# A change to a kernel

A Trainium2 kernel in raw Bass. Each change is traced through the code before it is run; then its result is given, and at the end why.

## The inputs

The reference program's inputs, by name, type and shape:

~~~text
x: float32 [6250, 128]
src: int32 [100000]
dst: int32 [100000]
edge_type_4: int32 [100000]
L0_gnn_W1l: float32 [128, 128]
L0_gnn_b1: float32 [128]
L0_gnn_W1r: float32 [128, 128]
L0_gnn_W2l: float32 [128, 128]
L0_gnn_b2: float32 [128]
L0_gnn_W2r: float32 [128, 128]
L1_gnn_W: float32 [128, 512]
L1_gnn_att_src: float32 [4, 128]
L1_gnn_att_dst: float32 [4, 128]
L1_gnn_bias: float32 [128]
L1_gnn_bn1_w: float32 [128]
L1_gnn_bn1_b: float32 [128]
L1_gnn_W1: float32 [128, 512]
L1_gnn_b1: float32 [512]
L1_gnn_W2: float32 [512, 128]
L1_gnn_b2: float32 [128]
L1_gnn_bn2_w: float32 [128]
L1_gnn_bn2_b: float32 [128]
L2_gnn_W_src: float32 [128, 128]
L2_gnn_W_dst: float32 [128, 128]
L2_gnn_att_src: float32 [2, 64]
L2_gnn_att_dst: float32 [2, 64]
L2_gnn_bias: float32 [128]
L2_gnn_prelu_w: float32 [128]
L3_gnn_weight: float32 [5, 128, 128]
L3_gnn_bias: float32 [5, 128]
~~~

## The kernel

This version passes the check below. Parts that the changes do not touch are left out, as marked.

~~~python
import numpy as np
import concourse.bass as bass
from concourse import mybir
from contextlib import ExitStack
F32 = mybir.dt.float32
BF16 = mybir.dt.bfloat16
I32 = mybir.dt.int32
ALU = mybir.AluOpType
ACT = mybir.ActivationFunctionType
AX = mybir.AxisListType
P = 128
N, D, E = 6250, 128, 100000
NT = -(-N // P)
NP = NT * P
NG = 7
NL = N - (NT - 1) * P
TQ = 7
EC = TQ * P
ER = -(-E // EC)
EP = ER * EC
ET = EP // P
CT = 4
CE = CT * P
# ... lines 24 to 26 left out
H1, H2, R = 4, 2, 4
# ... lines 28 to 32 left out
class Chain:
    def __init__(self, sem):
        self.sem, self.n = sem, 0
    def __call__(self, engine, ins):
        self.n += 1
        ins.then_inc(self.sem, 1)
        engine.wait_ge(self.sem, self.n)
class Count:
    def __init__(self, sem, ahead=0):
        self.sem, self.base, self.ahead = sem, 0, ahead
    def past(self, n):
        return n + (self.base + self.ahead)
    def by_last_lap(self, n):
        return n + self.base
class GroupChain:
    def __init__(self, count, wait_apart):
        self.count, self.wait_apart, self.per = count, wait_apart, 0
    def of(self, engine, i, per):
        self.per, at = per, 0
        def step(ins, apart=False):
            nonlocal at
            at += 1
            assert at <= per
            ins.then_inc(self.count.sem, 1)
            if apart:
                self.wait_apart(engine, self.count.sem, self.count.past(i * per + at))
            else:
                engine.wait_ge(self.count.sem, self.count.past(i * per + at))
# ... lines 61 to 63 left out
def build(nc, a, out):
    assert NT % NG == 0 and ET % CT == 0 and CHUNKS % NB == 0
    groups = NT // NG
    with ExitStack() as ctx:
        def sb(name, shape, dt=F32):
            return ctx.enter_context(nc.sbuf_tensor(name, shape, dt))
        def count(name, ahead=0):
            return Count(ctx.enter_context(nc.semaphore(name)), ahead)
# ... lines 72 to 78 left out
        start2_rows = dram("start2_rows", [EP, H2])
# ... lines 80 to 85 left out
        arena = sb("arena", [P, 14336])
        g = arena[:, 0:NT * D].rearrange("p (j d) -> p j d", d=D)
        g2 = arena[:, NT * D:2 * NT * D].rearrange("p (j d) -> p j d", d=D)
        weighted = sb("weighted", [P, 2, CT, H1 * P])
        weighted_flat = weighted[:, :, :, :].rearrange("p b t n -> p (b t n)")
# ... lines 91 to 100 left out
        keep = sb("keep", [ER, EC])
# ... lines 102 to 108 left out
        mask = sb("mask", [P, NB, CE], BF16)
        scan_t = sb("scan_t", [P, 2, CE])
        out_rows = sb("out_rows", [P, 2, CE + CT * H1])
        nodeval = sb("nodeval", [P, NT, 2 * H1])
# ... lines 113 to 118 left out
        before = sb("before", [NT, NT])
# ... lines 120 to 130 left out
        sc2 = sb("sc2", [P, 2 * H2])
# ... lines 132 to 139 left out
        pa, pb, pc, pd = [ctx.enter_context(nc.psum_tensor(n, [P, 2 * CE], F32)) for n in ("pa", "pb", "pc", "pd")]
        step = Chain(ctx.enter_context(nc.semaphore("vector_step")))
# ... lines 142 to 161 left out
        chunk_weighted = count("chunk_weighted")
        counted = count("counted", 1)
        chunk_turned = count("chunk_turned", NB)
        chunk_scanned = count("chunk_scanned", NB)
        chunk_back = count("chunk_back", 2)
        chunk_copied = count("chunk_copied", 2)
        written = [count(f"written{b}", 16) for b in range(2)]
        mask_loaded = [count(f"mask_loaded{c}") for c in range(NB)]
# ... lines 170 to 177 stand in the diff
        tile_out = count("tile_out", 2)
        tile_stored = [count(f"tile_stored{b}", 16) for b in range(2)]
        ff_up = count("ff_up", 1)
        ff_hidden = count("ff_hidden", 2)
        ff_down = count("ff_down", 1)
        ff_kept = count("ff_kept", 1)
        def wait_apart(engine, sem, value):
            engine.wait_ge(sem, value)
            engine.sem_inc(passed, 1)
        front_step = GroupChain(count("front_step"), wait_apart)
        post_step = GroupChain(count("post_step"), wait_apart)
        dst_i = arena[0:ER, 0:EC].bitcast(I32)
        src_i = arena[0:ER, EC:2 * EC].bitcast(I32)
        rel_i = arena[0:ER, 2 * EC:3 * EC].bitcast(I32)
        dst_f = arena[0:ER, 3 * EC:4 * EC]
        src_f = arena[0:ER, 4 * EC:5 * EC]
        tmp_f = arena[0:ER, 5 * EC:6 * EC]
        tmp_i = arena[0:ER, 6 * EC:7 * EC].bitcast(I32)
        prev_i = arena[0:ER, 7 * EC:7 * EC + 1].bitcast(I32)
        next_i = arena[0:ER, 7 * EC + 1:7 * EC + 2].bitcast(I32)
        prev_f = arena[0:ER, 7 * EC + 2:7 * EC + 3]
        next_f = arena[0:ER, 7 * EC + 3:7 * EC + 4]
        at = 7 * EC + 8
        def take(n):
            nonlocal at
            at += n
            return arena[:, at - n:at]
# ... lines 205 to 216 left out
        with nc.Block() as block:
            @block.vector
            def _(dve):
# ... lines 220 to 233 left out
                v.memset(out_rows[:, 0, :], 0.0).then_inc(cleared.sem, 1)
# ... lines 235 to 249 left out
            def _(pe):
                for c in (counted, ff_up, picked, masked, summed, chunk_turned, chunk_back, group_turned, group_product, ff_down):
                    pe.sem_inc(c.sem, c.ahead)
            @block.scalar
            def _(act):
                for c in (hot_made, chunk_scanned, chunk_copied, *written, tile_out, group_kept, *tile_stored, ff_hidden, ff_kept):
                    act.sem_inc(c.sem, c.ahead)
            @block.sync
            def _(sp):
                loads = 0
                def load(to, of, **single):
                    nonlocal loads
                    loads += 1
                    sp.dma_start(to, of, **single).then_inc(loaded.sem, 16)
                few = {"allow_slow_non_contiguous": True}
                sp.wait_ge(cleared.sem, 1)
                for to, name in ((dst_i, "dst"), (src_i, "src"), (rel_i, "edge_type_4")):
                    load(to[0:ERF, :], a[name][0:ERF * EC].rearrange("(q f) -> q f", f=EC))
                    load(to[ERF:ERF + 1, 0:TAIL], a[name][ERF * EC:E].rearrange("(q f) -> q f", q=1))
# ... lines 269 to 290 left out
                load(scan_rows[EP:EP + P, :], out_rows[:, 0, 0:D])
                load(scan1_rows[EP:EP + P, 0:D], out_rows[:, 0, 0:D])
# ... lines 293 to 309 left out
        with nc.Block() as block:
            @block.vector
            def _(dve):
# ... lines 313 to 326 left out
                v.tensor_tensor(keep[:, 1:EC], dst_f[:, 1:EC], dst_f[:, 0:EC - 1], ALU.is_equal)
                v.tensor_tensor(keep[:, 0:1], dst_f[:, 0:1], prev_f, ALU.is_equal)
                v.tensor_tensor(notlast[:, 0:EC - 1], dst_f[:, 0:EC - 1], dst_f[:, 1:EC], ALU.is_equal)
                step(dve, v.tensor_tensor(notlast[:, EC - 1:EC], dst_f[:, EC - 1:EC], next_f, ALU.is_equal))
                v.tensor_scalar(cut[:, :], keep[:, :], -1.0, BIG, ALU.add, ALU.mult)
                v.tensor_scalar(last[:, :], notlast[:, :], -1.0, 1.0, ALU.mult, ALU.add)
                v.tensor_copy(keep16[0:ER, :], keep[:, :])
# ... lines 334 to 394 left out
        def edge_pass(table, width, idx, mask_row, op0, op1, mode="plain"):
# ... lines 396 to 406 left out
            with nc.Block() as block:
# ... lines 408 to 418 left out
                def _(sp):
                    with sp.Fori(0, ITERS) as i:
                        for c in range(NB):
                            k = i * NB + c
                            sp.wait_ge(chunk_scanned.sem, chunk_scanned.by_last_lap(k + 1))
# ... lines 424 to 426 left out
                def _(dve):
                    v = nc.vector
                    def weigh(i, c):
# ... lines 430 to 432 left out
                        dve.wait_ge(chunk_turned.sem, chunk_turned.by_last_lap(k + NB - 1))
                        if mode == "count":
                            hot_hi, hot_lo = hot(b)
                            v.tensor_tensor(hot_hi, pd[:, 0:64].unsqueeze(1).broadcast_to([P, CT, 64]),
                                            hi_t[:, bass.ds(k * CT, CT)].unsqueeze(2).broadcast_to([P, CT, 64]), ALU.is_equal)
                            v.tensor_tensor(hot_lo, pd[:, 0:P].unsqueeze(1).broadcast_to([P, CT, P]),
                                            lo_t[:, bass.ds(k * CT, CT)].unsqueeze(2).broadcast_to([P, CT, P]), ALU.is_equal
                                            ).then_inc(chunk_weighted.sem, 1)
                        elif mode == "heads":
                            for t in range(CT):
                                ins = v.tensor_tensor(
                                    weighted[:, b, t, :].rearrange("p (h n) -> p h n", n=P),
                                    pd[:, 0:P].unsqueeze(1).broadcast_to([P, H1, P]),
                                    alpha_flat[:, bass.ds((k * CT + t) * H1, H1)].unsqueeze(2).broadcast_to([P, H1, P]), ALU.mult)
                            ins.then_inc(chunk_weighted.sem, 1)
                        else:
                            dve.wait_ge(gathered[c % NB].sem, gathered[c % NB].past((i + c // NB + 1) * 16 * CT))
                            half = D // H2
                            n = (c % NB) * CT * width
                            v.tensor_tensor(
                                weighted[:, b, :, 0:D].rearrange("p t (h n) -> p t h n", n=half),
                                arena[:, n:n + CT * width].rearrange("p (t h n) -> p t h n", h=H2, n=half),
                                alpha[:, bass.ds(k * CT, CT), 0:H2].unsqueeze(3).broadcast_to([P, CT, H2, half]), ALU.mult
                            ).then_inc(chunk_weighted.sem, 1)
                    def scan(i, c, more):
# ... lines 458 to 461 left out
                        if mode == "count":
                            dve.wait_ge(counted.sem, counted.past(k))
                            v.tensor_tensor(counts[:, :], counts[:, :], pc[0:64, b * CE:b * CE + P], ALU.add
                                            ).then_inc(counted.sem, 1)
                        dve.wait_ge(mask_loaded[c].sem, mask_loaded[c].past((i + 1) * 16))
                        dve.wait_ge(chunk_back.sem, chunk_back.by_last_lap(k + 1))
                        dve.wait_ge(chunk_scanned.sem, chunk_scanned.past(k))
                        v.tensor_tensor_scan(scan_t[:, b, :], mask[:, c, :], pa[:, b * CE:(b + 1) * CE],
                                             scan_t[:, 1 - b, CE - 1:CE], op0, op1).then_inc(chunk_scanned.sem, 1)
                    laps(dve, lambda: weigh(0, 0), scan)
                @block.tensor
                def _(pe):
                    def turn(i, c):
                        k, b, s = i * NB + c, c % 2, c % NB
                        if mode != "plain":
                            pe.wait_ge(chunk_weighted.sem, chunk_weighted.past(k + 1))
                        if mode != "halves":
                            pe.wait_ge(gathered[s].sem, gathered[s].past((i + c // NB + 1) * 16 * CT))
                        pe.wait_ge(chunk_scanned.sem, chunk_scanned.past(k - 1))
                        if mode == "count":
                            hot_hi, hot_lo = hot(b)
                            for t in range(CT):
                                nc.tensor.matmul(pc[0:64, b * CE:b * CE + P], hot_hi[:, t, :], hot_lo[:, t, :],
                                                 start=(t == 0), stop=(t == CT - 1))
                        for t in range(CT):
                            to = pa[:, b * CE + t * P:b * CE + (t + 1) * P]
                            if mode == "heads":
                                for hd in range(H1):
                                    ins = nc.tensor.matmul(to, rows(s, t)[:, hd * D:(hd + 1) * D],
                                                           weighted[:, b, t, hd * P:(hd + 1) * P],
                                                           start=(hd == 0), stop=(hd == H1 - 1))
                            elif mode == "halves":
                                ins = nc.tensor.transpose(to, weighted[:, b, t, 0:D], ident[:, :])
                            else:
                                ins = nc.tensor.transpose(to, rows(s, t), ident[:, :])
                        ins.then_inc(chunk_turned.sem, 1)
                    def back(i, c, more):
                        if more:
                            turn(i, c + 1)
                        k, b = i * NB + c, c % 2
                        pe.wait_ge(chunk_scanned.sem, chunk_scanned.past(k + 1))
                        pe.wait_ge(chunk_copied.sem, chunk_copied.by_last_lap(k + 1))
                        for t in range(CT):
                            ins = nc.tensor.transpose(pb[:, b * CE + t * P:b * CE + (t + 1) * P],
                                                      scan_t[:, b, t * P:(t + 1) * P], ident[:, :])
                        ins.then_inc(chunk_back.sem, 1)
                    laps(pe, lambda: turn(0, 0), back)
                @block.scalar
                def _(act):
                    def stage_numbers(k, c):
                        nc.scalar.copy(slot[:, c, :], idx[:, bass.ds(k * CT, CT)]).then_inc(idx_staged.sem, 1)
                    for c in range(NB):
                        stage_numbers(c, c)
                    with act.Fori(0, ITERS) as i:
                        for c in range(NB):
                            k, b = i * NB + c, c % 2
                            act.wait_ge(chunk_back.sem, chunk_back.past(k + 1))
                            act.wait_ge(written[b].sem, written[b].by_last_lap((i * 2 + c // 2 + 1) * 16))
                            ins = nc.scalar.copy(written_rows(b)[:, :, 0:D],
                                                 pb[:, b * CE:(b + 1) * CE].rearrange("p (t d) -> p t d", d=D))
                            if beside:
                                ins = nc.scalar.copy(written_rows(b)[:, :, D:D + beside], own_t[:, bass.ds(k * CT, CT), :])
                            ins.then_inc(chunk_copied.sem, 1)
                            act.wait_ge(chunk_copied.sem, chunk_copied.past(k + 1))
                            act.dma_start(target[bass.ds(k * CE, CE), :].rearrange("(t p) d -> p t d", p=P), written_rows(b)
# ... lines 527 to 541 left out
        def gather_results(pool, to, table, width):
# ... lines 543 to 545 left out
            for i in range(groups):
                for j in range(i * NG, (i + 1) * NG):
                    nc.gpsimd.indirect_dma_start(out=to[:, j, 0:width], out_offset=None, in_=table[:, :],
                                                 in_offset=bass.IndirectOffsetOnAxis(ap=last_idx[:, j:j + 1], axis=0)
# ... lines 550 to 581 left out
        def store_rows(table, rows):
            with nc.Block() as block:
                @block.sync
                def _(sp):
                    sp.dma_start(table.rearrange("(j p) d -> p j d", p=P), rows).then_inc(stored.sem, 16)
                    sp.wait_ge(stored.sem, stored.past(16))
            stored.base += 16
        def stage(s):
# ... lines 590 to 597 stand in the diff
                    def _(pool):
# ... lines 599 to 675 stand in the diff
                        n, rows = by_tile[2:]
                        with sp.Fori(0, groups) as i:
                            for t in range(NG):
                                b = t % 2
                                sp.wait_ge(tile_out.sem, tile_out.past(i * NG + t + 1))
                                to = rows(i * NG + t)
                                sp.dma_start(to, out_rows[:, b, 0:n] if len(to.shape) == 2 else
                                             out_rows[:, b, 0:n].rearrange("p (r d) -> p r d", d=D)
                                             ).then_inc(tile_stored[b].sem, 16)
                        for b in range(2):
                            sp.wait_ge(tile_stored[b].sem, tile_stored[b].past(16 * (4 - b) * groups))
                    if store is not None:
                        store(sp)
            group_staged.base += ns * groups
            for c in (group_turned, group_lhs, group_product, group_kept):
                c.base += groups
            if by_tile is not None:
                tile_product.base += NT
                tile_out.base += NT
                for b in range(2):
# ... lines 696 to 701 stand in the diff
            return t.unsqueeze(2).broadcast_to([P, NG, D])
        def group_across(t):
            return t.unsqueeze(1).broadcast_to([P, NG, D])
        def as_tiles(t):
            return t.rearrange("p (t d) -> p t d", d=D)
        LN_STEPS = 6
        def layernorm_group(dve, step, i, x_i, outs):
            v = nc.vector
# ... lines 710 to 715 stand in the diff
            v.tensor_scalar(var, var, 1.0 / D, LN_EPS, ALU.mult, ALU.add).then_inc(to_scalar.sem, 1)
            dve.wait_ge(to_vector.sem, to_vector.past(i + 1))
            step(v.reciprocal(mu, var))
            dve.wait_ge(group_turned.sem, group_turned.by_last_lap(i + 1))
            for to in outs:
                ins = v.scalar_tensor_tensor(out=to, in0=as_tiles(T1), scalar=0.0, in1=group_wide(mu), op0=ALU.max, op1=ALU.mult)
            ins.then_inc(group_staged.sem, 1)
        def deviations(act, i):
            act.wait_ge(to_scalar.sem, to_scalar.past(i + 1))
            nc.scalar.activation(ln_stat[:, 1, :], ln_stat[:, 1, :], ACT.Sqrt).then_inc(to_vector.sem, 1)
        def feed_forward():
            hidden = [arena[:, NT * D + k * NG * P:NT * D + (k + 1) * NG * P] for k in range(FF // P)]
            nk = FF // P
            ups = (pb, pd)
            with nc.Block() as block:
                @block.gpsimd
                def _(pool):
                    with pool.Fori(0, groups) as i:
                        wait_apart(pool, group_turned.sem, group_turned.by_last_lap(i + 1))
                        nc.gpsimd.tensor_copy(stage(0).rearrange("p (t d) -> p t d", d=D), h[:, bass.ds(i * NG, NG), :]
                                              ).then_inc(group_staged.sem, 1)
                @block.tensor
                def _(pe):
                    with pe.Fori(0, groups) as i:
                        pe.wait_ge(group_staged.sem, group_staged.past(i + 1))
# ... lines 741 to 743 left out
                        pe.wait_ge(group_lhs.sem, group_lhs.past(i + 1))
                        for k in range(nk):
                            pe.wait_ge(ff_hidden.sem, ff_hidden.by_last_lap(i * nk + k + 1))
                            for lo, hi in ((0, CE), (CE, NG * P)):
                                ins = nc.tensor.matmul(ups[k % 2][:, lo:hi], ff1[:, k * P:(k + 1) * P], lhs(0)[:, lo:hi],
# ... lines 749 to 751 left out
                        pe.wait_ge(ff_kept.sem, ff_kept.by_last_lap(i + 1))
                        for t in range(NG):
                            for k in range(nk):
                                ins = nc.tensor.matmul(pc[:, t * P:(t + 1) * P], hidden[k][:, t * P:(t + 1) * P], ff2[:, k, :],
# ... lines 756 to 758 left out
                def _(act):
                    with act.Fori(0, groups) as i:
                        for k in range(nk):
                            act.wait_ge(ff_down.sem, ff_down.by_last_lap(i + 1))
                            act.wait_ge(ff_up.sem, ff_up.past(i * nk + k + 1))
                            nc.scalar.activation(hidden[k], ups[k % 2][:, 0:NG * P], ACT.Relu, bias=ff1_b[:, k:k + 1]
                                                 ).then_inc(ff_hidden.sem, 1)
                @block.vector
                def _(dve):
                    with dve.Fori(0, groups) as i:
                        dve.wait_ge(ff_up.sem, ff_up.past(i * nk))
                        dve.wait_ge(group_turned.sem, group_turned.past(i + 1))
                        nc.vector.tensor_copy(lhs(0), pa[:, 0:NG * P]).then_inc(group_lhs.sem, 1)
                        dve.wait_ge(ff_down.sem, ff_down.past(i + 1))
                        nc.vector.tensor_copy(g[:, bass.ds(i * NG, NG), :], pc[:, 0:NG * P].rearrange("p (t d) -> p t d", d=D)
                                              ).then_inc(ff_kept.sem, 1)
            group_staged.base += groups
            group_turned.base += groups
            group_lhs.base += groups
# ... lines 778 to 781 left out
        def column_sums(rows):
            four = NT - 1 - (NT - 1) % 4
            assert four == NT - 1
            with nc.Block() as block:
                @block.tensor
                def _(pe):
                    nc.tensor.matmul(pa[:, 0:4 * D], ones[:, :], rows[:, 0:4, :].rearrange("p j d -> p (j d)"), start=True, stop=False)
                    with pe.Fori(1, NT // 4) as j:
                        nc.tensor.matmul(pa[:, 0:4 * D], ones[:, :], rows[:, bass.ds(j * 4, 4), :].rearrange("p j d -> p (j d)"),
# ... lines 791 to 819 left out
        EA = weighted_flat[0:ER, 0:H1 * EC].rearrange("q (h f) -> q h f", f=EC)
        FROM_DST = arena[0:ER, 0:2 * H1 * EC].rearrange("q (h f) -> q h f", f=EC)
        START = arena[0:ER, 2 * H1 * EC:4 * H1 * EC]
        M = arena[0:ER, 2 * H1 * EC:3 * H1 * EC].rearrange("q (h f) -> q h f", f=EC)
        own_t = arena[:, 8192:8192 + ET * H1].rearrange("p (t h) -> p t h", h=H1)
        DEN = arena[0:ER, 3 * H1 * EC:4 * H1 * EC].rearrange("q (h f) -> q h f", f=EC)
        def segment_scan(n, to, of, kind):
            with_, flag, op0, op1, start = {"sum": (keep, 0, ALU.mult, ALU.add, 0.0),
# ... lines 828 to 833 left out
            with nc.Block() as block:
                @block.vector
                def _(dve):
                    v = nc.vector
                    for k in range(n):
                        step(dve, v.tensor_tensor_scan(to(k)[:, way], with_[:, way], of(k)[:, way], start, op0, op1))
                        v.tensor_copy(ends[:, 0, k:k + 1], to(k)[:, end:end + 1])
# ... lines 841 to 846 left out
                    step(dve, v.tensor_copy(carry[:, 0:n], pb[0:ER, 0:n]))
                    for k in range(n):
                        v.tensor_tensor_scan(to(k)[:, way], with_[:, way], of(k)[:, way], carry[:, k:k + 1], op0, op1)
                @block.tensor
                def _(pe):
# ... lines 852 to 854 left out
                    nc.tensor.transpose(pb[0:ER, 0:P], ends_row[:, out_of[0]:out_of[1]], ident[:, :]).then_inc(turned.sem, 1)
            ends_ready.base += 2
            turned.base += 2
        def look_up_scores(heads, start_rows, width):
            hots = weighted_flat[:, 0:2 * CE].bitcast(BF16).rearrange("p (b a n) -> p b a n", b=2, a=2)
            hot_hi = weighted_flat[:, 2 * CE:2 * CE + 2 * CT * HI].rearrange("p (b t j) -> p b t j", b=2, t=CT)
            left = weighted_flat[:, 3 * CE:5 * CE].rearrange("p (b n) -> p b n", b=2)
            hi_i = weighted_flat[:, 5 * CE:5 * CE + ET].bitcast(I32)
            hi = out_rows[:, :, :].rearrange("p b n -> p (b n)")[:, 0:ET]
            ways = heads * HI
            picks = [(pa, pb)[c // 2][:, c % 2 * CE:c % 2 * CE + CT * ways] for c in range(NB)]
            with nc.Block() as block:
                @block.vector
                def _(dve):
                    v = nc.vector
                    v.memset(arena[:, 0:EP * width // P], 0.0).then_inc(cleared.sem, 1)
# ... lines 871 to 878 left out
                    def make_hot(i, c):
                        k, b, s = i * NB + c, c % 2, c % NB
                        dve.wait_ge(mask_loaded[s].sem, mask_loaded[s].past((i + c // NB + 1) * 16))
                        dve.wait_ge(picked.sem, picked.by_last_lap(k + 1))
# ... lines 883 to 891 left out
                    def begin():
                        make_hot(0, 0)
                        make_mask(0, 0)
                    def leave_one(i, c, more):
# ... lines 896 to 899 left out
                        dve.wait_ge(summed.sem, summed.by_last_lap(k + 1))
                        dve.wait_ge(picked.sem, picked.past(k + 1))
                        kept = left[:, b, 0:CT * ways]
# ... lines 903 to 909 left out
                        v.tensor_reduce(alpha[:, bass.ds(k * CT, CT), 0:heads],
                                        kept.rearrange("p (t h j) -> p t h j", h=heads, j=HI), AX.X, ALU.add
                                        ).then_inc(summed.sem, 1)
                    laps(dve, begin, leave_one)
                @block.tensor
                def _(pe):
                    with pe.Fori(0, ITERS) as i:
                        for c in range(NB):
                            k, b = i * NB + c, c % 2
                            pe.wait_ge(hot_made.sem, hot_made.past(k + 1))
                            pe.wait_ge(masked.sem, masked.by_last_lap(k + 1))
# ... lines 921 to 929 left out
                def _(pool):
                    pool.wait_ge(stored.sem, stored.past(16))
                    for j in range(NT):
                        nc.gpsimd.indirect_dma_start(out=start_rows[:, :],
                                                     out_offset=bass.IndirectOffsetOnAxis(ap=start_idx[:, j:j + 1], axis=0),
# ... lines 935 to 938 left out
                def _(sp):
                    sp.wait_ge(cleared.sem, cleared.past(1))
                    sp.dma_start(start_rows.rearrange("(p e) w -> p (e w)", p=P), arena[:, 0:EP * width // P]).then_inc(stored.sem, 16)
                    with sp.Fori(0, ITERS) as i:
                        for c in range(NB):
                            k = i * NB + c
                            sp.wait_ge(hot_made.sem, hot_made.by_last_lap(k + 1))
                            sp.dma_start(mask[:, c, :], lo_row[0:1, bass.ds(k * CE, CE)].broadcast_to([P, CE])
# ... lines 947 to 959 left out
        def attention(heads, start_rows, with_self):
# ... lines 961 to 1015 left out
            turns = [(EA[:, hd, :], alpha[:, :, hd]) for hd in range(heads)]
            if with_self:
                turns += [(FROM_DST[:, heads + hd, :], own_t[:, :, hd]) for hd in range(heads)]
            with nc.Block() as block:
                @block.tensor
                def _(pe):
                    for k, (row, _) in enumerate(turns):
                        if k >= 2:
                            pe.wait_ge(ends_ready.sem, ends_ready.past(k - 1))
                        for f in range(TQ):
                            ins = nc.tensor.transpose((pa, pb)[k % 2][:, f * P:f * P + ER], row[:, f * P:(f + 1) * P],
# ... lines 1027 to 1029 left out
                def _(dve):
                    for k, (_, tiles) in enumerate(turns):
                        dve.wait_ge(turned.sem, turned.past(k + 1))
                        nc.vector.tensor_copy(tiles.rearrange("p (q f) -> p f q", f=TQ),
                                              (pa, pb)[k % 2][:, 0:TQ * P].rearrange("p (f q) -> p f q", q=P)[:, :, 0:ER]
                                              ).then_inc(ends_ready.sem, 1)
            turned.base += len(turns)
            ends_ready.base += len(turns)
        def scores_to_rows(heads):
            with nc.Block() as block:
                @block.tensor
                def _(pe):
                    for hd in range(heads):
# ... lines 1043 to 1045 left out
                        for f in range(TQ):
                            ins = nc.tensor.transpose((pa, pb)[hd % 2][0:ER, f * P:(f + 1) * P], tiles[:, f, :], ident[:, :])
                        ins.then_inc(turned.sem, 1)
                @block.vector
                def _(dve):
                    for hd in range(heads):
                        dve.wait_ge(turned.sem, turned.past(hd + 1))
                        nc.vector.tensor_copy(EA[:, hd, :], (pa, pb)[hd % 2][0:ER, 0:EC]).then_inc(ends_ready.sem, 1)
            turned.base += heads
# ... lines 1055 to 1060 stand in the diff
        cum = arena[0:NT, 0:P]
        firsts = arena[0:NT, 2 * P:3 * P]
        has = arena[0:NT, 3 * P:4 * P]
        total = arena[0:NT, 4 * P:4 * P + 1]
        offset = arena[0:NT, 4 * P + 1:4 * P + 2]
        with nc.Block() as block:
            @block.vector
            def _(dve):
# ... lines 1069 to 1085 left out
                v.tensor_copy(last_idx[:, :], pb[:, 0:NT])
                v.tensor_copy(start_idx[:, :], pb[:, P:P + NT])
                v.reciprocal(rcount[:, :], pb[:, 2 * P:2 * P + NT])
            @block.tensor
            def _(pe):
# ... lines 1091 to 1093 left out
                for k, t in enumerate((cum, firsts, has)):
                    ins = nc.tensor.transpose(pb[:, k * P:k * P + NT], t, ident[0:NT, 0:NT])
# ... lines 1096 to 1098 left out
        def sage(layer):
            final = layer == 1
            def front(dve, i):
                dve.wait_ge(group_here.sem, group_here.past(i + 1))
                dve.wait_ge(group_turned.sem, group_turned.by_last_lap(i + 1))
                nc.vector.tensor_tensor(as_tiles(stage(0)), middle(g, i), group_wide(rcount[:, bass.ds(i * NG, NG)]), ALU.mult
                                        ).then_inc(group_staged.sem, 1)
            def scalar_front(act, i):
# ... lines 1107 to 1117 stand in the diff
                if not final:
                    ins.then_inc(group_kept.sem, 1)
                    return
                step(ins)
                top = ln_stat[:, 0, :]
                step(v.tensor_reduce(top, as_tiles(T3), AX.X, ALU.max))
                v.tensor_tensor(as_tiles(T3), as_tiles(T3), group_wide(top), ALU.subtract).then_inc(to_scalar.sem, 1)
                dve.wait_ge(to_scalar.sem, to_scalar.past(i * n_s + 2))
# ... lines 1126 to 1135 stand in the diff
            def store(sp):
                with sp.Fori(0, groups) as i:
                    sp.wait_ge(group_kept.sem, group_kept.past(i + 1))
                    sp.dma_start(h_tab[bass.ds(i * NG * P, NG * P), :].rearrange("(j p) d -> p j d", p=P), middle(h, i)
                                 ).then_inc(stored.sem, 16)
                sp.wait_ge(stored.sem, stored.past(16 * groups))
            project(2, front, None, ([w0[:, 2 * layer, :], w0[:, 2 * layer + 1, :]], bias_sum[:, layer * D:(layer + 1) * D], D),
                    post, scalar_front=scalar_front, scalar_post=scalar_post,
                    gathers=lambda pool: gather_results(pool, g, scan_rows, D), store=None if final else store)
            post_step.done(groups)
            to_scalar.base += n_s * groups
            to_vector.base += n_v * groups
# ... lines 1148 to 1150 left out
        edge_pass(h_tab, D, src_idx, keep_row, ALU.mult, ALU.add)
        sage(1)
        def front(dve, i):
            step = front_step.of(dve, i, 1 + LN_STEPS)
            x_i = middle(x, i)
            dve.wait_ge(sums_ready.sem, sums_ready.past(1))
            step(nc.vector.tensor_tensor(x_i, x_i, group_wide(stat[:, 0, bass.ds(i * NG, NG)]), ALU.subtract), apart=True)
# ... lines 1158 to 1165 stand in the diff
        sums_ready.base += 1
        front_step.done(groups)
        to_scalar.base += groups
        to_vector.base += groups
        with nc.Block() as block:
            @block.vector
            def _(dve):
                v = nc.vector
                s_src, s_dst = nodeval[:, :, 0:H1], nodeval[:, :, H1:2 * H1]
# ... lines 1175 to 1185 left out
        sums = arena[:, 0:NT * DH].rearrange("p (j d) -> p j d", d=DH)
        own_rows = [arena[:, NT * DH + b * NG * H1 * D:NT * DH + (b + 1) * NG * H1 * D].rearrange("p (t n) -> p t n", t=NG)
                    for b in range(2)]
        with nc.Block() as block:
# ... lines 1190 to 1193 left out
            def _(sp):
                for i in range(groups):
                    b = i % 2
                    if i >= 2:
                        sp.wait_ge(group_kept.sem, group_kept.past(i - 1))
# ... lines 1199 to 1201 left out
            def _(dve):
                v = nc.vector
                def add_own(i, b, lap):
# ... lines 1205 to 1207 left out
                    for hd in range(H1):
                        for t in range(NG):
                            j = bass.ds(i * NG + t, 1)
# ... lines 1211 to 1215 left out
                    h_i = middle(h, i)
                    step(v.scalar_tensor_tensor(out=h_i, in0=sums[:, bass.ds(i * NG, NG), 0:D], scalar=1.0 / H1, in1=h_i,
                                                     op0=ALU.mult, op1=ALU.add))
                    v.tensor_tensor(h_i, h_i, group_across(vec["L1_gnn_bias"][:, :]), ALU.add).then_inc(group_kept.sem, 1)
                with dve.Fori(0, groups // 2) as lap:
# ... lines 1221 to 1228 left out
        group_kept.base += groups
# ... lines 1230 to 1240 left out
                nc.vector.tensor_tensor(g, g, h[:, :, :], ALU.add)
        batchnorm(g, vec["L1_gnn_bn2_w"][:, :])
        def front(dve, i):
            step = front_step.of(dve, i, 3 + LN_STEPS)
            v = nc.vector
            g_i, x_i = middle(g2, i), middle(x, i)
            step(v.tensor_tensor(g_i, g_i, group_across(mean[:, :]), ALU.mult))
# ... lines 1248 to 1255 stand in the diff
        front_step.done(groups)
        to_scalar.base += groups
        to_vector.base += groups
        with nc.Block() as block:
            @block.vector
            def _(dve):
                nc.vector.tensor_copy(startval[:, :, 0:H2], nodeval[:, :, H2:2 * H2])
        attention(H2, start2_rows, False)
        edge_pass(h_tab, D, src_idx, keep_row, ALU.mult, ALU.add, "halves")
        def front(dve, i):
            step = front_step.of(dve, i, 4 + LN_STEPS)
            v = nc.vector
            g_i, x_i = middle(g, i), middle(x, i)
            dve.wait_ge(group_here.sem, group_here.past(i + 1))
            step(v.tensor_tensor(g_i, g_i, group_across(vec["L2_gnn_bias"][:, :]), ALU.add))
            step(v.scalar_tensor_tensor(out=as_tiles(T1), in0=g_i, scalar=0.0, in1=group_across(vec["L2_gnn_prelu_w"][:, :]),
                                             op0=ALU.min, op1=ALU.mult))
# ... lines 1273 to 1280 stand in the diff
                gathers=lambda pool: gather_results(pool, g, scan_rows, D))
        front_step.done(groups)
        to_scalar.base += groups
        to_vector.base += groups
        edge_pass(y_tab, D, y_idx, cut_row, ALU.add, ALU.max)
        with nc.Block() as block:
            @block.gpsimd
# ... lines 1288 to 1290 left out
            def _(dve):
                with dve.Fori(0, groups) as i:
                    dve.wait_ge(group_here.sem, group_here.past(i + 1))
                    nc.vector.tensor_tensor(middle(x, i), middle(x, i), middle(g, i), ALU.add).then_inc(group_kept.sem, 1)
            @block.sync
            def _(sp):
                for i in range(groups):
                    sp.wait_ge(group_kept.sem, group_kept.past(i + 1))
# ... lines 1299 to 1319 left out
~~~

## The check

Each version is built for the chip and then run in the instruction-level simulator with its race detector on. The run must end, and the outputs must be finite and agree with the reference within bounds. A version can fail by a data race, a semaphore race, a deadlock, NaN or inf, wrong values, a read of memory that it has not written, or a refusal by the build. The simulator fills memory that was never written with NaN and refuses most reads of bytes that still belong to an earlier tile.

## Change 1, to the kernel above

~~~diff
--- before.py
+++ after.py
@@ -170,8 +170,8 @@
         group_staged = count("group_staged")
         group_turned = count("group_turned", 1)
         group_lhs = count("group_lhs")
-        group_product = count("group_product", 1)
-        group_kept = count("group_kept", 1)
+        group_product = count("group_product", 2)
+        group_kept = count("group_kept", 2)
         to_scalar = count("to_scalar")
         to_vector = count("to_vector")
         tile_product = count("tile_product")
@@ -590,8 +590,19 @@
             return weighted_flat[:, s * NG * P:(s + 1) * NG * P]
         def lhs(s):
             return weighted_flat[:, (2 + s) * NG * P:(3 + s) * NG * P]
+        def group_steps(engine, begin, step):
+            begin()
+            with engine.Fori(0, (groups - 2) // 2) as pair:
+                for b in range(2):
+                    step(pair * 2 + b, b, 2)
+            for i in range((groups - 2) // 2 * 2, groups):
+                step(i, i % 2, min(groups - 1 - i, 2))
         def project(ns, front, by_tile, by_group, post, begin=None, scalar_front=None, scalar_post=None, gathers=None, store=None):
             turns = (pa, pd)
+            def turned_input(s, b):
+                if ns == 1:
+                    return weighted_flat[:, (1 + b) * NG * P:(2 + b) * NG * P]
+                return weighted_flat[:, (2 + s) * NG * P:(3 + s) * NG * P] if b == 0 else more_lhs[s]
             with nc.Block() as block:
                 if gathers is not None:
                     @block.gpsimd
@@ -599,77 +610,84 @@
                         gathers(pool)
                 @block.vector
                 def _(dve):
-                    front(dve, 0)
-                    with dve.Fori(0, groups - 1) as i:
-                        front(dve, i + 1)
+                    def begin_fronts():
+                        front(dve, 0)
+                        front(dve, 1)
+                    def step(i, b, left):
+                        if left > 1:
+                            front(dve, i + 2)
                         dve.wait_ge(group_product.sem, group_product.past(i + 1))
-                        post(dve, i)
-                    dve.wait_ge(group_product.sem, group_product.past(groups))
-                    post(dve, groups - 1)
+                        post(dve, i, b)
+                    group_steps(dve, begin_fronts, step)
                 @block.tensor
                 def _(pe):
-                    def turn(i):
+                    def turn(i, first=False):
                         pe.wait_ge(group_staged.sem, group_staged.past((i + 1) * ns))
+                        if not first:
+                            pe.wait_ge(group_lhs.sem, group_lhs.past(i))
                         for s in range(ns):
                             for t in range(NG):
                                 ins = nc.tensor.transpose(turns[s][:, t * P:(t + 1) * P], stage(s)[:, t * P:(t + 1) * P], ident[:, :])
                         ins.then_inc(group_turned.sem, 1)
-                    def multiply(i):
+                    def multiply(i, b):
                         pe.wait_ge(group_lhs.sem, group_lhs.past(i + 1))
-                        pe.wait_ge(group_kept.sem, group_kept.by_last_lap(i + 1))
+                        pe.wait_ge(group_kept.sem, group_kept.past(i if by_tile is not None else i - 1))
                         for t in range(NG):
                             if by_tile is not None:
                                 ws, bias, n, _ = by_tile
                                 pe.wait_ge(tile_out.sem, tile_out.by_last_lap(i * NG + t + 1))
                                 to = pb[:, t % 2 * CE:t % 2 * CE + n]
-                                ins = nc.tensor.matmul(to, lhs(0)[:, t * P:(t + 1) * P], ws, start=True, stop=(bias is None))
+                                ins = nc.tensor.matmul(to, turned_input(0, b)[:, t * P:(t + 1) * P], ws, start=True, stop=(bias is None))
                                 if bias is not None:
                                     ins = nc.tensor.matmul(to, one_rows[:, :], bias, start=False, stop=True)
                                 ins.then_inc(tile_product.sem, 1)
                             ws, bias, n = by_group
-                            to = pc[:, t * n:(t + 1) * n]
+                            to = products(b if by_tile is None else 0)[:, t * n:(t + 1) * n]
                             for s in range(ns):
-                                ins = nc.tensor.matmul(to, lhs(s)[:, t * P:(t + 1) * P], ws[s],
+                                ins = nc.tensor.matmul(to, turned_input(s, b)[:, t * P:(t + 1) * P], ws[s],
                                                        start=(s == 0), stop=(bias is None and s == ns - 1))
                             if bias is not None:
                                 ins = nc.tensor.matmul(to, one_rows[:, :], bias, start=False, stop=True)
                         ins.then_inc(group_product.sem, 1)
-                    turn(0)
-                    with pe.Fori(0, groups - 1) as i:
-                        multiply(i)
-                        turn(i + 1)
-                    multiply(groups - 1)
+                    def step(i, b, left):
+                        if left > 0:
+                            turn(i + 1)
+                        multiply(i, b)
+                    group_steps(pe, lambda: turn(0, True), step)
                 @block.scalar
                 def _(act):
-                    def keep(i):
+                    def keep(i, b):
                         act.wait_ge(group_turned.sem, group_turned.past(i + 1))
-                        act.wait_ge(group_product.sem, group_product.by_last_lap(i + 1))
+                        act.wait_ge(group_product.sem, group_product.past(i - 1))
                         for s in range(ns):
-                            ins = nc.scalar.copy(lhs(s), turns[s][:, 0:NG * P])
+                            ins = nc.scalar.copy(turned_input(s, b), turns[s][:, 0:NG * P])
                         ins.then_inc(group_lhs.sem, 1)
-                    def products(i):
+                    def copy_product(i, t):
+                        n, b = by_tile[2], t % 2
+                        act.wait_ge(tile_product.sem, tile_product.past(i * NG + t + 1))
+                        use = i * (4 - b) + t // 2
+                        act.wait_ge(tile_stored[b].sem, tile_stored[b].by_last_lap(use * 16 + 16))
+                        nc.scalar.copy(out_rows[:, b, 0:n], pb[:, b * CE:b * CE + n]).then_inc(tile_out.sem, 1)
+                    def begin_groups():
+                        if begin is not None:
+                            begin(act)
+                        scalar_front(act, 0)
+                        scalar_front(act, 1)
+                        keep(0, 0)
+                    def step(i, b, left):
+                        if left > 0:
+                            keep(i + 1, 1 - b)
                         if by_tile is not None:
-                            n = by_tile[2]
                             for t in range(NG):
-                                b = t % 2
-                                act.wait_ge(tile_product.sem, tile_product.past(i * NG + t + 1))
-                                use = i * (4 - b) + t // 2
-                                act.wait_ge(tile_stored[b].sem, tile_stored[b].by_last_lap(use * 16 + 16))
-                                nc.scalar.copy(out_rows[:, b, 0:n], pb[:, b * CE:b * CE + n]).then_inc(tile_out.sem, 1)
-                        if scalar_post is not None:
+                                if t == NG // 2 and left > 1:
+                                    scalar_front(act, i + 2)
+                                copy_product(i, t)
+                        else:
+                            if left > 1:
+                                scalar_front(act, i + 2)
                             act.wait_ge(group_product.sem, group_product.past(i + 1))
-                            scalar_post(act, i)
-                    if begin is not None:
-                        begin(act)
-                    if scalar_front is not None:
-                        scalar_front(act, 0)
-                    with act.Fori(0, groups - 1) as i:
-                        keep(i)
-                        if scalar_front is not None:
-                            scalar_front(act, i + 1)
-                        products(i)
-                    keep(groups - 1)
-                    products(groups - 1)
+                            scalar_post(act, i, b)
+                    group_steps(act, begin_groups, step)
                 @block.sync
                 def _(sp):
                     if by_tile is not None:
@@ -696,6 +714,8 @@
                     tile_stored[b].base += 16 * (4 - b) * groups
             if gathers is not None:
                 results_gathered()
+        def products(b):
+            return (pc, pb)[b]
         def middle(t, i):
             return t[:, bass.ds(i * NG, NG), :]
         def group_wide(t):
@@ -710,6 +730,8 @@
             mu, var = ln_stat[:, 0, :], ln_stat[:, 1, :]
             step(v.tensor_reduce(mu, x_i, AX.X, ALU.add))
             step(v.tensor_scalar(mu, mu, 1.0 / D, None, ALU.mult))
+            if not (isinstance(i, int) and i == 0):
+                dve.wait_ge(group_staged.sem, group_staged.past(i))
             step(v.tensor_tensor(as_tiles(T1), x_i, group_wide(mu), ALU.subtract))
             step(v.tensor_tensor(T2, T1, T1, ALU.mult))
             step(v.tensor_reduce(var, as_tiles(T2), AX.X, ALU.add))
@@ -1055,6 +1077,7 @@
             ends_ready.base += heads
         T1, T2 = arena[:, 2 * NT * D:2 * NT * D + NG * D], arena[:, 2 * NT * D + NG * D:2 * NT * D + 2 * NG * D]
         T3 = arena[:, NT * D:NT * D + NG * D]
+        more_lhs = [arena[:, NT * D + k * NG * D:NT * D + (k + 1) * NG * D] for k in (1, 2)]
         layernorm_relu(g)
         store_rows(h_tab, h[:, :, :])
         edge_pass(h_tab, D, src_idx, keep_row, ALU.mult, ALU.add, "count")
@@ -1107,11 +1130,12 @@
                 wait_apart(act, group_turned.sem, group_turned.by_last_lap(i + 1))
                 nc.scalar.copy(as_tiles(stage(1)), middle(h, i)).then_inc(group_staged.sem, 1)
             n_s, n_v = (2, 2) if final else (1, 1)
-            def post(dve, i):
+            def post(dve, i, b):
                 v = nc.vector
                 h_i, x_i = middle(h, i), middle(x, i)
                 step = post_step.of(dve, i, 2 if final else 0)
-                v.tensor_scalar(T1, pc[:, 0:NG * D], 0.0, None, ALU.min).then_inc(to_scalar.sem, 1)
+                dve.wait_ge(group_kept.sem, group_kept.past(i))
+                v.tensor_scalar(T1, products(b)[:, 0:NG * D], 0.0, None, ALU.min).then_inc(to_scalar.sem, 1)
                 dve.wait_ge(to_vector.sem, to_vector.past(i * n_v + 1))
                 ins = v.scalar_tensor_tensor(out=as_tiles(T3) if final else h_i, in0=as_tiles(T1), scalar=-1.0, in1=as_tiles(T2),
                                              op0=ALU.add, op1=ALU.add)
@@ -1126,10 +1150,10 @@
                 v.tensor_tensor(x_i, x_i, as_tiles(T3), ALU.add)
                 wait_apart(dve, to_vector.sem, to_vector.past(i * n_v + 2))
                 v.tensor_reduce(stat[:, 1, bass.ds(i * NG, NG)], as_tiles(T1), AX.X, ALU.add).then_inc(group_kept.sem, 1)
-            def scalar_post(act, i):
+            def scalar_post(act, i, b):
                 act.wait_ge(to_scalar.sem, to_scalar.past(i * n_s + 1))
                 nc.scalar.activation(T1, T1, ACT.Exp)
-                nc.scalar.activation(T2, pc[:, 0:NG * D], ACT.Relu).then_inc(to_vector.sem, 1)
+                nc.scalar.activation(T2, products(b)[:, 0:NG * D], ACT.Relu).then_inc(to_vector.sem, 1)
                 if final:
                     act.wait_ge(to_scalar.sem, to_scalar.past(i * n_s + 2))
                     nc.scalar.activation(T1, T3, ACT.Exp).then_inc(to_vector.sem, 1)
@@ -1158,8 +1182,8 @@
             layernorm_group(dve, step, i, x_i, (middle(h, i), as_tiles(stage(0))))
         def logarithms(act):
             nc.scalar.activation(stat[:, 0, :], stat[:, 1, :], ACT.Ln).then_inc(sums_ready.sem, 1)
-        def post(dve, i):
-            nc.vector.tensor_copy(nodeval[:, bass.ds(i * NG, NG), :], pc[:, 0:NG * 2 * H1].rearrange("p (t k) -> p t k", k=2 * H1)
+        def post(dve, i, b):
+            nc.vector.tensor_copy(nodeval[:, bass.ds(i * NG, NG), :], products(0)[:, 0:NG * 2 * H1].rearrange("p (t k) -> p t k", k=2 * H1)
                                   ).then_inc(group_kept.sem, 1)
         project(1, front, (w1[:, :], None, H1 * D, lambda j: x1_tab[bass.ds(j * P, P), :]), ([sc1[:, :]], None, 2 * H1), post,
                 begin=logarithms, scalar_front=deviations)
@@ -1248,8 +1272,8 @@
             step(v.tensor_tensor(g_i, g_i, group_across(vec["L1_gnn_bn2_b"][:, :]), ALU.add))
             step(v.tensor_tensor(x_i, x_i, g_i, ALU.add), apart=True)
             layernorm_group(dve, step, i, x_i, (as_tiles(stage(0)),))
-        def post(dve, i):
-            nc.vector.tensor_copy(nodeval[:, bass.ds(i * NG, NG), 0:2 * H2], pc[:, 0:NG * 2 * H2].rearrange("p (t k) -> p t k", k=2 * H2)
+        def post(dve, i, b):
+            nc.vector.tensor_copy(nodeval[:, bass.ds(i * NG, NG), 0:2 * H2], products(0)[:, 0:NG * 2 * H2].rearrange("p (t k) -> p t k", k=2 * H2)
                                   ).then_inc(group_kept.sem, 1)
         project(1, front, (w2[:, :], None, D, lambda j: h_tab[bass.ds(j * P, P), :]), ([sc2[:, :]], None, 2 * H2), post,
                 scalar_front=deviations)
@@ -1273,8 +1297,8 @@
             step(v.scalar_tensor_tensor(out=g_i, in0=g_i, scalar=0.0, in1=as_tiles(T1), op0=ALU.max, op1=ALU.add))
             step(v.tensor_tensor(x_i, x_i, g_i, ALU.add), apart=True)
             layernorm_group(dve, step, i, x_i, (as_tiles(stage(0)),))
-        def post(dve, i):
-            nc.vector.tensor_tensor(middle(x, i), middle(x, i), as_tiles(pc[:, 0:NG * D]), ALU.add).then_inc(group_kept.sem, 1)
+        def post(dve, i, b):
+            nc.vector.tensor_tensor(middle(x, i), middle(x, i), as_tiles(products(0)[:, 0:NG * D]), ALU.add).then_inc(group_kept.sem, 1)
         y_rows = y_tab.rearrange("(r n) d -> n r d", r=R)
         project(1, front, (w3[:, 0:R * D], bias_sum[:, 2 * D:(2 + R) * D], R * D, lambda j: y_rows[bass.ds(j * P, P), :, :]),
                 ([w3[:, R * D:(R + 1) * D]], bias_sum[:, (2 + R) * D:(3 + R) * D], D), post, scalar_front=deviations,
~~~

### Trace

1. Hunks in order.
   - `group_product` and `group_kept` get ahead 2.
   - `group_steps` (new) gives every engine the same order of groups. `turned_input` (new) doubles the transposed operand.
   - DVE loop: fronts run two groups ahead.
   - PE loop: `turn(i + 1)` comes before `multiply(i)`, with new waits on `group_lhs` and `group_kept`.
   - ACT loop: `keep(i + 1)` is early, and `scalar_front(i + 2)` falls inside the tile copies.
   - `products(b)` picks `pc` or `pb`. `layernorm_group` gains a wait on `group_staged`.
   - `more_lhs` takes arena columns. The four `post` functions and `scalar_post` take `b`; sage's `post` waits on `group_kept`.

2. Loop indices. NT = 49 and NG = 7, so groups = 7 and `(groups - 2) // 2` = 2. The Fori covers i = 0, 1, 2, 3 with left 2. The tail covers 4 (left 2), 5 (left 1) and 6 (left 0). Fronts are 0 and 1 at the beginning, then 2 to 6. Turns are 0, then 1 to 6 at i = 0 to 5; keeps likewise. Each group is visited once with b = i % 2, and in `keep(i + 1, 1 - b)` the parity agrees. All totals are 7, which matches `c.base += groups`.

3. Semaphore arithmetic. Does the new ahead reach the semaphores? The start-up block does `pe.sem_inc(c.sem, c.ahead)` for `group_product` and `act.sem_inc(c.sem, c.ahead)` for `group_kept`, so both begin at 2. `past(n)` then means n real increments. The printed other users (`group_kept.past(i - 1)` in the own-rows block, `past(i + 1)` in the stores) use `past` and shift along. Uses in lines left out cannot be judged.

4. Memory of `turned_input`. `weighted_flat` has 2*4*512 = 4096 columns.
   - For ns = 1, `stage(0)` is 0..896 and the two inputs are 896..1792 and 1792..2688, so they are disjoint.
   - For ns = 2, the stages are 0..1792 and b = 0 uses 1792..3584. b = 1 uses `more_lhs`, arena 7168..8064 and 8064..8960.
   - `g` ends at 6272, T3 is 6272..7168, and T1 and T2 begin at 12544. The new areas touch none of these.
   - Does `g2` hold something live? Only sage uses ns = 2, and sage(1) already writes T3 inside `g2`. The printed read `middle(g2, i)` is in the later ns = 1 project, whose inputs lie in `weighted_flat`. No printed line keeps `g2` across sage.

5. Reuse of the turned inputs. `keep(i)` overwrites the buffer that `multiply(i - 2)` reads, so i - 1 products are required, and `group_product.past(i - 1)` asks exactly that. keep(0) asks base + 1 and keep(1) base + 2, both met at once. keep(2) asks one real product, and keep(6) asks five, so multiply(4) is done. The increment sits on the last matmul of `multiply`, and matmuls complete in order according to the Trainium skill's TensorE page.

6. Reuse of `pa` and `pd`. `turn(i + 1)` now runs before `multiply(i)`, so the old protection through the multiply's lhs wait is gone. Its replacement is `group_lhs.past(i)` inside `turn`: turn(1) needs keep(0), turn(4) needs keep(3), turn(6) needs keep(5). turn(0) skips it, as nothing in this project has been turned yet.

7. Product banks. Each of `pa` to `pd` is 1024 fp32, that is two 2 KiB banks. In sage, `products` alternates `pc` and `pb`, and 896 columns fit. No tile output uses `pb` there, since by_tile is None. `multiply(i)` waits `group_kept.past(i - 1)`, so post(i - 2) has finished with that buffer: multiply(2) needs post(0), and multiply(6) needs post(4). With tiles, `products(0)` is always `pc`, `pb` holds tile halves, and `multiply(i)` waits `past(i)`, hence post(i - 1).
   ACT also reads the product in sage through the Relu. Can PE overwrite under that read? DVE waits `to_vector` before its last operation, which raises `group_kept`, so the Relu read is included. DVE's and ACT's own reads of a bank are split by `to_scalar`.

8. T1, T2 and T3 in sage. Two products can now be ready together. Can post(i + 1) overwrite T1 while post(i) reads it? The added `dve.wait_ge(group_kept.sem, group_kept.past(i))` precedes the T1 write. In the final layer the increment is on the closing reduce of T1, which follows the wait on ACT's second Exp. ACT writes T2 for i + 1 only after the next `to_scalar`, so T2 and T3 inherit this order.

9. Layernorm wait. In front(i), `group_staged.past(i)` asks for fronts 0 to i - 1, raised by the same DVE earlier; front(0) skips it with int 0. `layernorm_group` runs in the ns = 1 projects, where each front increments once, so the count is right and cannot block. The earlier write of `mu` precedes this wait: is the last read of `mu` by the previous outs still open? The visible opening steps of these fronts wait for completion of a later DVE instruction, and the VectorE queue is strict FIFO, so the read is past. Stage reuse is still closed by `group_turned.by_last_lap(i + 1)`, which with ahead 1 asks i turns.

10. Deadlock, sage. DVE front(1) and ACT scalar_front(1) need turn(0), which needs only the two stage-0 increments. ACT then does keep(0). turn(1) needs staged 4 and one lhs. DVE front(2) needs turn(1), and ACT keep(1) and scalar_front(2) need turn(1) too. multiply(0) needs keep(0), then post(0) and scalar_post(0) run. Middle, i = 3: turn(4) needs front(4), done in DVE step 2, and keep(3), done in ACT step 2; multiply(3) needs post(1). Last, i = 6: only multiply, post and scalar_post remain. Could a staged total of 2(i + 1) be met by one engine's increments alone? Each engine's front(i + 1) waits for turn(i), so neither runs ahead.

11. Deadlock, ns = 1. ACT does deviations 0 and 1, then keep(0). front(1) sends its `to_scalar` before it waits for turn(0), so deviations(1) passes. In ACT step 0, keep(1) waits for turn(1), fed by front(1) and keep(0). Copies 0 to 2 run, then deviations(2) waits for front(2), which DVE runs before it waits for product 1. Copies 3 to 6 follow. In step 1, front(3) comes after post(0), and product(0) is complete once PE ends multiply(0), whose tiles ACT has drained. turn(2) needs front(2) and keep(1), both past. Steps 5 and 6 drop the front, and the cycle stays open.

12. Names and shapes. `scalar_front` is now unconditional, and all printed projects pass one. `scalar_post` is reached only with by_tile None, in sage, which supplies it. The removed inner `products(i)` leaves the outer `products(b)` visible, and `more_lhs` is bound before the calls. GpSimd touches none of the new PSUM operands, and copies from PSUM into SBUF are legal for ACT.

13. Weighing. The riskiest new access is ACT's write of the second turned input during PE's multiply, closed by `group_product.past(i - 1)`. Next is PE's early turn over `pa`, closed by `group_lhs.past(i)`. T1 reuse across posts is closed by the added `group_kept` wait. No fault followed from the printed lines; what remains is unseen users of the two counts. The forecast is a pass.

Verdict before the run: it passes the check (chance of passing: 87 in 100).

### Result

The version failed with a data race.

~~~text
PsumBankConflict: PSUM bank conflict (core 0): Activation READ(pb) and the earlier PE WRITE(pb) both use PSUM bank 2, partitions 0-31, and nothing orders them: the earlier instruction is PE instruction #4484 and engine Activation is only synchronized with PE instructions through #4475.
Prior Instruction I-3214 :  PE Matmult wait:S[tile_out]>=R[PE_tmp_3211] out=[dt.float32@pb_set:[[1024, 128], [1, 512]]] in=[dt.float32@w1_set:[[512, 128], [1, 512]], dt.float32@weighted_set+1792:[[4096, 128], [1, 128]]] start_tensor_calc=True stop_tensor_calc=True tile_size=(128, 128) tile_position=(0, 0)  update:S[tile_product]++1
Current Instruction I-3441 : ACT TensorCopy wait:S[tile_stored0]>=R[Activation_tmp_3438] out=[dt.float32@out_rows_set:[[1056, 128], [1, 512]]] in=[dt.float32@pb_set:[[1024, 128], [1, 512]]]  update:S[tile_out]++1
~~~

## Trying a fix

Activation reads the first half of `pb` (bank 2) into `out_rows` while a PE matmul writes it. The matmul's operand `weighted_set+1792` is `turned_input(0, 1)` at t = 0 of an odd group. NG is 7, so t = 6 of group i - 1 and t = 0 of group i both use half 0. With ahead 2, the `tile_out` wait for t = 0 asks for only i * NG - 1 real copies, omitting t = 6. Formerly `keep(i)` followed those copies, so the `group_lhs` wait covered it; moving `keep(i + 1)` before the copies removed that. The t = 0 matmul must wait for all i * NG copies. Later tiles already wait enough, and `out_rows` counts uses per buffer, so the PE wait alone needs mending.

~~~diff
--- before.py
+++ after.py
@@ -636,5 +636,5 @@
                             if by_tile is not None:
                                 ws, bias, n, _ = by_tile
-                                pe.wait_ge(tile_out.sem, tile_out.by_last_lap(i * NG + t + 1))
+                                pe.wait_ge(tile_out.sem, tile_out.by_last_lap(i * NG + max(t + 1, 2)))
                                 to = pb[:, t % 2 * CE:t % 2 * CE + n]
                                 ins = nc.tensor.matmul(to, turned_input(0, b)[:, t * P:(t + 1) * P], ws, start=True, stop=(bias is None))
~~~

At t = 0 the wait becomes base + 2 + i * NG, so every earlier copy is complete; group 0 meets it with the ahead of 2. The new risk is a deadlock: the copies of group i - 1 need `multiply(i - 1)` and `front(i + 1)`, which needs only `turn(i)`. Both PE steps precede `multiply(i)`, so no cycle forms. The total is unchanged. A second fault hidden behind this one is the main remaining doubt, so a pass is likely. Chance of passing: 88 in 100.

The patched version passed the check.

The run bears out that nothing ordered the last copy of a group before the first matmul of the next; the patched version was not run on a chip. The patch cures the fault and gives up the overlap of tile 0 with the preceding tile-6 copy. Halves of `pb` chosen by `(b + t) % 2` in `multiply` and `copy_product` could keep it, where `b` is the parity of the group, which `copy_product` would have to be given, and `out_rows` stays on `t % 2`; this is untested.

The forecast's `front(i + 1)`, "which needs only `turn(i)`", also follows `post(i - 2)` on DVE and waits for `deviations(i + 1)` on ACT, which comes after the first three copies of group i - 1. Those need only `multiply(i - 1)` and earlier work, so this closes no cycle.

## Why change 1 failed

The rule is that a matmul may enter a half of `pb` only after the copy of the last tile that used that half, counted over all groups and not within one. Tile number 7i + t has half `t % 2`, and because NG is odd the parity does not alternate across a group boundary.

`group_kept.past(i)` cannot order the last copy of group i - 1, since it vouches for DVE's `post` and what DVE waited for before it, and DVE waits for nothing that follows that copy.

The fault is real on a chip: the copy can read the next group's tile, and the Trainium skill's PSUM page says a TensorE write beside a ScalarE read of one bank and quadrant raises `PSUM_COLLISION` and mostly returns wrong data.

The trace in hindsight. Step 7 passed over the place with "`pb` holds tile halves" and never counted `pe.wait_ge(tile_out.sem, tile_out.by_last_lap(i * NG + t + 1))`. It assumed that an unchanged wait, two copies ahead, still suits two halves across a group boundary. With i = 1 and t = 0 the wait asks 8 + base, which is 6 real copies, while the half was last used by the seventh.

Step 6 saw that the reorder takes away protection given by the `group_lhs` wait, but followed only `pa` and `pd`.

Step 11 is false where it says of multiply(0) "whose tiles ACT has drained": its last tile, t = 6, asks only 5 real copies, so tiles 5 and 6 may still be uncopied when PE goes on. Step 13 then ranked two other accesses as the riskiest.

To carry over. When a reorder moves a producer's signal ahead of copies that it used to follow, recount each unchanged buffer wait at the group boundary. With an odd number of tiles over two halves chosen by `t % 2` within each group, the last tile of one group and the first of the next share a half, so a wait that lags by two copies is one short.
